# A change to a kernel

A Trainium2 kernel in raw Bass for eight cores. Each change is traced through the code before it is run; then its result is given, and at the end why.

## The inputs

From the reference program:

~~~python
kernel_name = 'mk_seq_preln_d1_jaxref_2048_43f538'
~~~

The reference program's inputs, by name, type and shape, before any split over the cores:

~~~text
L0_attn_x: float32 [4, 2048, 2048]
L0_attn_w_dq: float32 [2048, 768]
L0_attn_g_q: float32 [768]
L0_attn_w_uq: float32 [768, 3072]
L0_attn_w_dkv: float32 [2048, 512]
L0_attn_w_kr: float32 [2048, 64]
L0_attn_g_kv: float32 [512]
L0_attn_w_uk: float32 [512, 2048]
L0_attn_w_uv: float32 [512, 2048]
L0_attn_w_o: float32 [2048, 2048]
L0_ffn_wq_gate: int32 [5632, 2048]
L0_ffn_s_gate: float32 [5632]
L0_ffn_wq_up: int32 [5632, 2048]
L0_ffn_s_up: float32 [5632]
L0_ffn_wq_down: int32 [2048, 5632]
L0_ffn_s_down: float32 [2048]
~~~

## The kernel

This version passes the check below. Parts that the changes do not touch are left out, as marked.

~~~python
import math
import numpy as np
import ml_dtypes
import concourse.bass as bass
import concourse.mybir as mybir
from concourse.bass_utils import run_bass_kernel_spmd
F32 = mybir.dt.float32
BF16 = mybir.dt.bfloat16
I32 = mybir.dt.int32
AF = mybir.ActivationFunctionType
ALU = mybir.AluOpType
AX = mybir.AxisListType
S = 2048
DM = 2048
H = 16
NOPE = 128
RD = 64
VD = 128
QL = 768
KVL = 512
HID = 5632
NQ = 1024
NT = 16
SCALE = float(1.0 / math.sqrt(192.0))
LN_EPS = 1e-5
RMS_EPS = 1e-6
MAGIC = 8388608.0
NH = HID // 128
TOP = 229344
BASE = TOP - 200 * 1024
STG = 4
RING = 12
AHEAD = 8
SLOTS = 11
PIECES = 4 * NH
UNITS = 24
NU = H * UNITS
KRING = 3
LOOK = 2
LAG = 3
PRING = 6
ORDER = ((0, 0), (0, 1), (0, 2), (0, 3), (0, 4), (1, 0), (0, 5), (1, 1), (0, 6), (1, 2), (0, 7), (1, 3),
         (1, 8), (1, 9), (1, 10), (1, 11), (1, 4), (1, 12), (1, 5), (1, 13), (1, 6), (1, 14), (1, 7), (1, 15))
FIRST = (0, 5)
LAST = (10, 23)
KEY_STEPS = (2, 7, 12, 17)
NORM_STEPS = (20, 21, 22, 23)
BOUND_STEP = 8
TURN_STEPS = (16, 30)
ROOT_BITS = float(0x1FBD1DF5)
C_HI = 6.28125
C_MID = float(np.float32(2 * np.pi - C_HI))
C_LO = float(np.float64(2 * np.pi) - np.float64(C_HI) - np.float64(np.float32(C_MID)))
INV2PI = float(1.0 / (2 * np.pi))
LOG1E4_32 = float(np.log(10000.0) / 32.0)
class Count:
    def __init__(self, nc, name, table):
        self.guard = nc.semaphore(name)
        self.h = self.guard.__enter__()
        self.name, self.table, self.n = name, table, 0
    def up(self, *key, by=1):
        self.n += by
        self.table[(self.name,) + key] = self.n
        return self.h, by
    def dma(self, *key):
        return self.up(*key, by=16)
    def also(self, *key):
        self.table[(self.name,) + key] = self.n
    def at(self, *key):
        return self.h, self.table.get((self.name,) + key, 1)
    def now(self):
        return self.h, self.n
class Alloc:
    def __init__(self, nc):
        self.nc = nc
        self.guards = {}
        self.order = {}
        self.k = 0
    def put(self, name, g):
        t = g.__enter__()
        self.guards[name] = g
        self.order[name] = self.k
        self.k += 1
        return t
    def sb(self, name, shape, dt, side=None):
        return self.put(name, self.nc.sbuf_tensor("%s__%d" % (name, self.k), shape, dt, side=side))
    def ps(self, name, shape, dt=F32):
        return self.put(name, self.nc.psum_tensor("%s__%d" % (name, self.k), shape, dt))
    def free(self, *names):
        for name in sorted(names, key=lambda n: -self.order[n]):
            self.guards.pop(name).__exit__(None, None, None)
            self.order.pop(name)
class Mem:
    pass
def dram(nc):
    d = Mem()
    def inp(name, shape, dt=F32):
        return nc.dram_tensor(name, shape, dt, kind="ExternalInput").ap()
    d.x_own = inp("x_own", [NQ, DM])
    d.x_oth = inp("x_oth", [NQ, DM])
    d.pos = inp("pos", [128, NT])
    d.second = inp("second", [128, 1])
    d.w_kvr = inp("w_kvr", [128, 16, KVL + RD])
    d.w_cq = inp("w_cq", [128, 16, QL])
    d.g_q_b = inp("g_q_b", [128, QL])
    d.g_kv_b = inp("g_kv_b", [128, KVL])
    d.w_uq_pe = inp("w_uq_pe", [128, 6, 1024])
    d.w_uq_no = inp("w_uq_no", [2, 128, 6, 1024])
    d.w_uk = inp("w_uk", [4, 128, 4, 512])
    d.w_uv = inp("w_uv", [128, 4, H * VD])
    d.w_o = inp("w_o", [H * VD, DM])
    d.wg = inp("wg", [NH, 128, DM], I32)
    d.s_gate_t = inp("s_gate_t", [128, NH])
    d.wu = inp("wu", [NH, 128, DM], I32)
    d.s_up_t = inp("s_up_t", [128, NH])
    d.wd = inp("wd", [4, 11, 128, 2048], I32)
    d.s_down_b = inp("s_down_b", [128, DM])
    d.y_out = nc.dram_tensor("y", [NQ, DM], F32, kind="ExternalOutput").ap()
    d.x1_scr = nc.dram_tensor("x1_scr", [NQ, DM], F32, kind="Internal").ap()
    return d
def memory(nc):
    al, m = Alloc(nc), Mem()
    m.al = al
    sb, ps = al.sb, al.ps
    def at(name, shape, dt, kb):
        return nc.alloc_sbuf_tensor_at(name, shape, dt, offset=BASE + int(kb * 1024))
    m.iden = sb("iden", [128, 128], BF16)
    m.pick = sb("pick", [128, 255], BF16)
    m.mask = sb("mask", [128, 128], BF16)
    m.ones16 = sb("ones16", [64, 16], BF16)
    m.rec = [sb("rec%d" % i, [128, 2, 2], F32) for i in range(2)]
    m.epsln = sb("epsln", [128, 1], F32)
    m.epsrms = sb("epsrms", [128, 1], F32)
    m.sgate_c = sb("sgate_c", [128, NH], F32)
    m.sup_c = sb("sup_c", [128, NH], F32)
    m.pos = sb("pos", [128, NT], F32)
    m.second = sb("second", [128, 1], F32)
    m.invf = sb("invf", [128, 32], F32)
    m.invfr = sb("invfr", [128, 32], F32)
    m.st = [sb("st%d" % i, [128, 32], F32) for i in range(3)]
    m.st2 = [sb("st2%d" % i, [128, 32], F32) for i in range(2)]
    m.rs = [sb("rs%d" % i, [128, 8], F32) for i in range(2)]
    m.warm = sb("warm", [128, 1], F32)
    m.qs = sb("qs", [128, 8, 16], BF16)
    m.qsf = sb("qsf", [128, 2, 16], F32)
    m.kmx = sb("kmx", [128, 32], F32)
    m.ra = sb("ra", [128, 4, 32], F32)
    m.kvn = [at("kvn%d" % i, [128, KVL + RD], BF16, -2.75 + 1.125 * i) for i in range(2)]
    m.x = [at("x%d" % i, [128, DM], F32, 8 * i if i < 4 else 140 + 8 * (i - 4)) for i in range(6)]
    m.ta, m.tk, m.t1, m.t2 = [at("trig%d" % i, [128, NT, 32], F32, 32 + 2 * i) for i in range(4)]
    m.cqn = [at("cqn%d" % i, [128, QL], BF16, 156 + 1.5 * i) for i in range(2)]
    m.gq = at("gq", [128, QL], F32, 159)
    m.idif = at("idif", [128, 128], F32, 46)
    m.mdif = at("mdif", [128, 64], F32, 46.5)
    m.v = at("v", [128, H, 16, VD + 1], BF16, -0.5)
    m.wo_sb = at("wo_sb", [128, 16, DM], BF16, 0)
    m.kvT = at("kvT", [128, 4, S], BF16, 64)
    m.kpe = at("kpe", [65, S], BF16, 80)
    m.cqT = at("cqT", [128, 6, NQ], BF16, 84)
    m.cos = at("cos", [128, NT, 32], F32, 96)
    m.sin = at("sin", [128, NT, 32], F32, 98)
    m.wcq = at("wcq", [128, 16, QL], BF16, 100)
    m.wq = [at("wq%d" % i, [128, 6, 1024], BF16, 100 + 12 * i) for i in range(3)]
    m.wuv = at("wuv", [128, 4, H * VD], BF16, 124)
    m.h = [at("h%d" % i, [128, DM], BF16, 164 + 4 * i) for i in range(2)]
    m.hT = [at("hT%d" % i, [128, 16, 128], BF16, 172 + 4 * i) for i in range(2)]
    m.gkv = at("gkv", [128, KVL], F32, 198)
    m.wkvr = at("wkvr", [128, 16, KVL + RD], BF16, 180)
    m.qa = at("qa", [128, 32, 32], F32, 152)
    m.qb = at("qb", [128, 32, 32], F32, 156)
    m.qr = [at("qr%d" % i, [128, H, 2, 32], BF16, 160 + 2 * i) for i in range(2)]
    m.qrs = [at("qrs%d" % i, [128, H, RD], BF16, 164 + 2 * i) for i in range(2)]
    m.qsq = [at("qsq%d" % i, [128, 512], BF16, 96 + 2 * i) for i in range(2)]
    m.q = at("q", [128, H, NQ], BF16, 136)
    m.qpe = at("qpe", [65, H, NQ], BF16, 168)
    m.kno = [at("kno%d" % i, [128, S], BF16, 108 + 4 * i if i < 2 else 88) for i in range(KRING)]
    m.pen = at("pen", [128, 512], F32, 116)
    m.sums = at("sums", [128, 512], F32, 118)
    m.bnd = at("bnd", [16, NQ], BF16, -2.5)
# ... lines 180 to 186 left out
    m.x1t = [at("x1t%d" % i, [128, DM], F32, 64 + 8 * i) for i in range(2)]
    m.h2 = [at("h2%d" % i, [128, DM], BF16, 192 + 4 * i) for i in range(2)]
    m.xc = [at("xc%d" % i, [128, 8, 512], BF16, 80 + 8 * i) for i in range(7)]
    m.stg = [at("stg%d" % i, [128, 1024], I32, 168 + 4 * i) for i in range(STG)]
    m.b12 = at("b12", [128, 1024], BF16, 184)
# ... lines 192 to 222 left out
    al.free("ps_cx0", "ps_f", "ps_s2", "ps_s1", "ps_s0", "ps_cx1")
    m.ps_t2 = ps("ps_t2", [128, 16, 128], BF16)
    m.ps_o = [ps("ps_o%d" % i, [128, 512]) for i in range(6)]
    al.free("ps_t2", *["ps_o%d" % i for i in range(6)])
    m.ps_m = [None] * 8
    for i in (6, 7, 0, 1, 2, 3, 4, 5):
# ... lines 229 to 237 left out
        def c(name):
            self.every.append(Count(nc, name, table))
            return self.every[-1]
# ... lines 241 to 256 left out
    def leave(self):
        for c in reversed(self.every):
            c.guard.__exit__(None, None, None)
def x_slot(n):
    return n % 4 if n < 8 else 4 + n % 2
def kv_bank(m, n):
    return m.ps_v[0] if n < 8 and n % 2 else m.ps_kv
def turned_count(s, n):
    return s.act if n < 8 else s.dve
def head_of(u):
    return u // UNITS
def slot_of(u):
    return ORDER[u % UNITS][0]
def block_of(u):
    return ORDER[u % UNITS][1]
def first_of(u):
    return u % UNITS in FIRST
def last_of(u):
    return u % UNITS in LAST
def pass_of(u):
    return 2 * head_of(u) + slot_of(u)
def last_unit(p):
    return p // 2 * UNITS + LAST[p % 2]
def is_masked(u):
    return slot_of(u) == 0 or block_of(u) >= 8
def start_of(u):
    return 64 * (block_of(u) % 8) if is_masked(u) else 0
def ready(s, u):
    return s.pool.at("masked", u) if is_masked(u) else s.act.at("exp", u)
def key_step(i):
    return KEY_STEPS.index(i % UNITS) if head_of(i) < H - LOOK and i % UNITS in KEY_STEPS else None
def norm_step(i):
    return NORM_STEPS.index(i % UNITS) if head_of(i) < H - LOOK and i % UNITS in NORM_STEPS else None
def turn_step(i):
    if i % UNITS == TURN_STEPS[0]:
        return 2 * head_of(i)
    if i >= UNITS and i % UNITS == TURN_STEPS[1] - UNITS:
        return 2 * head_of(i) - 1
    return None
PEN, KEYS, NORMS = range(3)
TASKS = []
# ... lines 298 to 302 left out
TASK_HEAD = H - len(TASKS) // 2
def task_event(j):
    kind, h, n = TASKS[j]
    return {PEN: ("pe sums", n), KEYS: ("k", h, n), NORMS: ("k sums", h)}[kind]
def sync_program(e, d, m, s):
    def rows(n):
        src = d.x_oth if n < 8 else d.x_own
        e.dma_start(out=m.x[x_slot(n)][:, :], in_=src[(n % 8) * 128:(n % 8 + 1) * 128, :]).then_inc(*s.x_in[x_slot(n)].dma(n))
# ... lines 311 to 328 left out
def gpsimd_program(e, d, m, s):
# ... lines 330 to 350 left out
    for t in range(8):
        b = t % 2
        e.wait_ge(*s.dve.at("q products", t))
        if t >= 2:
            e.wait_ge(*s.pe.at("q turned", t - 2))
            e.wait_ge(*s.act.at("q pe squares", t - 2))
        e.tensor_tensor(m.qr[b][:, :, 0, :], qa[:, :, 0, :], qb[:, :, 1, :], ALU.subtract).then_inc(*pool.up("q lower", t))
        e.tensor_tensor(m.qr[b][:, :, 1, :], qa[:, :, 1, :], qb[:, :, 0, :], ALU.add).then_inc(*pool.up("q rotated", t))
    def key_weights(g):
        e.dma_start(out=m.wuk[g % 2][:, :, :], in_=d.w_uk[g, :, :, :]).then_inc(*s.wuk_in[g % 2].dma(g))
# ... lines 361 to 371 left out
    def out_rows(c):
        e.dma_start(out=m.wo_sb[:, c, :], in_=d.w_o[c * 128:(c + 1) * 128, :]).then_inc(*s.wo_in[c].dma("o"))
# ... lines 374 to 392 left out
def tensor_program(t, d, m, s):
    pe = s.pe
    def turn(n):
        t.wait_ge(*s.act.at("h", n))
        if n == 0:
            t.wait_ge(*s.dve.at("identity"))
        else:
            t.wait_ge(*s.dve.at("hT", n - 1))
            t.wait_ge(*s.act.at("hT", n - 1))
        for c in range(16):
            i = t.transpose(m.ps_h[:, c, :], m.h[n % 2][:, c * 128:(c + 1) * 128], m.iden[:, :])
            if c in (7, 15):
                i.then_inc(*pe.up("turned", n, c // 8))
    def project_kv(n):
        t.wait_ge(*s.dve.at("hT", n))
        t.wait_ge(*s.act.at("hT", n))
        if n >= 2:
            t.wait_ge(*s.dve.at("kv", n - 2 if n < 9 else n - 1))
        for c in range(16):
            if n == 0 and c % 4 == 0:
                t.wait_ge(*s.wkvr_in[c // 4].at("kvr"))
            i = t.matmul(kv_bank(m, n)[:, :], m.hT[n % 2][:, c, :], m.wkvr[:, c, 0:KVL], start=(c == 0), stop=(c == 15))
        i.then_inc(*pe.up("kv", n))
    def project_rest(n):
# ... lines 417 to 419 left out
        if n >= 8:
            if n > 8:
                t.wait_ge(*s.dve.at("cq", n - 1))
            for c in range(16):
                if n == 8 and c % 4 == 0:
                    t.wait_ge(*s.wcq_in[c // 4].at("cq"))
                t.matmul(m.ps_cq[:, 0:512], hT[:, c, :], m.wcq[:, c, 0:512], start=(c == 0), stop=(c == 15))
# ... lines 427 to 430 left out
    def turn_kv(n):
        t.wait_ge(*s.dve.at("kv", n))
        t.wait_ge(*s.dve.at("k rotated", n))
        if n > 8:
            t.wait_ge(*s.dve.at("cqT", n - 1))
        elif n:
            t.wait_ge(*s.act.at("kvT", n - 1))
        for c in range(4):
            t.transpose(m.ps_t[:, c, :], m.kvn[n % 2][:, c * 128:(c + 1) * 128], m.iden[:, :])
        t.transpose(m.ps_t[0:64, 4, :], m.kvn[n % 2][:, KVL:KVL + RD], m.iden[:, :]).then_inc(*pe.up("kv turned", n))
    def turn_cq(n):
        t.wait_ge(*s.dve.at("cq", n))
        t.wait_ge(*s.dve.at("kvT", n))
        for c in range(6):
            i = t.transpose(m.ps_t[:, c, :], m.cqn[n % 2][:, c * 128:(c + 1) * 128], m.iden[:, :])
        i.then_inc(*pe.up("cq turned", n))
    def values(pair, part):
        t.wait_ge(*s.dve.at("kvT", 8 + pair))
# ... lines 449 to 484 left out
    def rotated_part(n):
# ... lines 486 to 492 left out
        for c in range(6):
            for half in range(2):
                i = t.matmul(qp[:, half * 512:(half + 1) * 512], m.cqT[:, c, n * 128:(n + 1) * 128],
                             m.wq[0][:, c, half * 512:(half + 1) * 512], start=(c == 0), stop=(c == 5))
        i.then_inc(*pe.up("q pe", n))
    def turn_queries(n):
        t.wait_ge(*s.pool.at("q rotated", n))
        if n:
            t.wait_ge(*s.act.at("q pe", n - 1))
        rows = m.qr[n % 2][:, :, :, :].rearrange("p h two f -> p h (two f)")
        for h in range(H):
            i = t.transpose(m.ps_qt[:, h, :], rows[:, h, :], m.iden[:, :])
        i.then_inc(*pe.up("q turned", n))
    def query_half(h, n):
            if h % 8 == 0 and n == 0:
                t.wait_ge(*s.wq_in[1 + h // 8].at("no", h // 8))
            j = 2 * h + n
# ... lines 510 to 525 left out
    def query_norms(h):
        if h == 8:
            t.wait_ge(*s.act.at("q length", 0))
        for n in range(2):
            t.wait_ge(*s.act.at("q squares", h, n))
            t.matmul(m.ps_nq[:, n * 512:(n + 1) * 512], m.pick[:, 127 - h:255 - h], m.qsq[n][:, :],
                     start=(h % 8 == 0), stop=(h % 8 == 7)).then_inc(*pe.up("q norms", h, n))
    def rotated_norms(g):
        t.wait_ge(*s.dve.at("q pe sums", 7))
        for n in range(8):
            t.matmul(m.ps_nq[0:16, n * 128:(n + 1) * 128], m.qs[:, n, :], m.iden[:, :], start=False, stop=False)
    def project_keys(h, n, out):
        g = h // 4
        if h % 4 == 0 and n == 0:
            t.wait_ge(*s.wuk_in[g % 2].at(g))
        for c in range(4):
            i = t.matmul(out, m.wuk[g % 2][:, c, (h % 4) * 128:(h % 4 + 1) * 128], m.kvT[:, c, n * 512:(n + 1) * 512],
                         start=(c == 0), stop=(c == 3))
        i.then_inc(*pe.up("k", h, n))
    def key_norms(h, n, out, squares):
        t.wait_ge(*s.dve.at("k squares", h, n))
        r = 127 - 32 * n - h
        t.matmul(out, m.pick[:, r:r + 128], squares, start=(n == 0), stop=(n == 3)).then_inc(*pe.up("k norms", h, n))
# ... lines 549 to 583 left out
    for i in range(NU + LAG):
# ... lines 585 to 622 left out
        for j in range(a0 // 128, 4):
            i_mm = t.matmul(m.ps_cx[b][:, j // 2, j % 2 * (VD + 1):(j % 2 + 1) * (VD + 1)], m.p[:, u % PRING, j * 128:(j + 1) * 128],
                            m.v[:, h, kc, :], start=first_of(u) and j % 2 == 0, stop=last_of(u) and j == 3,
                            skip_group_check=True)
        i_mm.then_inc(*pe.up("values", u))
    tensor_second(t, d, m, s)
def turn_context(t, m, s, p):
    t.wait_ge(*s.dve.at("ctx rows", p))
    for j in range(4):
        c = 256 * (j // 2 * 4 + 3) + j % 2 * 128
        i = t.transpose(m.ps_cx[p % 2][:, :, :].rearrange("p b c -> p (b c)").bitcast(BF16)[:, c:c + 128],
                        m.cxn[p % 2][:, j * 128:(j + 1) * 128], m.iden[:, :])
    i.then_inc(*s.pe.up("ctx turned", p))
def vector_program(v, d, m, s):
    dve = s.dve
    def after():
        v.wait_ge(*dve.now())
# ... lines 640 to 679 left out
    def turned_left(n):
        v.wait_ge(*s.pe.at("turned", n, 0))
        if n >= 2:
            v.wait_ge(*s.pe.at("projected", n - 2))
        v.tensor_copy(m.hT[n % 2][:, 0:8, :], m.ps_h[:, 0:8, :]).then_inc(*dve.up("hT", n))
    def kv_rows(n):
        rs = m.rs[n % 2]
        v.wait_ge(*s.act.at("kv dev", n))
        v.reciprocal(rs[:, 4:5], rs[:, 2:3]).then_inc(*dve.up("kv rdev", n))
        after()
        if n >= 2:
            v.wait_ge(*s.pe.at("kv turned", n - 2))
        v.scalar_tensor_tensor(m.kvn[n % 2][:, 0:KVL], kv_bank(m, n)[:, :], rs[:, 4:5], m.gkv[:, :],
                               ALU.mult, ALU.mult).then_inc(*dve.up("kv", n))
    def rotate_key(n):
        v.wait_ge(*(s.act.at("cq dev", n) if n >= 8 else s.pe.at("projected", n)))
        kr = m.ps_cq[:, QL:QL + RD].rearrange("p (two f) -> p two f", two=2)
        v.tensor_tensor(m.ra[:, 0:2, :], kr, m.cos[:, n, :].unsqueeze(1).to_broadcast([128, 2, 32]), ALU.mult).then_inc(*dve.up("k cos", n))
        v.tensor_tensor(m.ra[:, 2:4, :], kr, m.sin[:, n, :].unsqueeze(1).to_broadcast([128, 2, 32]), ALU.mult).then_inc(*dve.up("k sin", n))
        after()
        v.tensor_sub(m.kvn[n % 2][:, KVL:KVL + 32], m.ra[:, 0, :], m.ra[:, 3, :]).then_inc(*dve.up("k lower", n))
        v.tensor_add(m.kvn[n % 2][:, KVL + 32:KVL + 64], m.ra[:, 1, :], m.ra[:, 2, :]).then_inc(*dve.up("k rotated", n))
    def cq_rows(n):
        rs = m.rs[n % 2]
        v.reciprocal(rs[:, 5:6], rs[:, 3:4]).then_inc(*dve.up("cq rdev", n))
        after()
        if n >= 10:
            v.wait_ge(*s.pe.at("cq turned", n - 2))
        v.scalar_tensor_tensor(m.cqn[n % 2][:, :], m.ps_cq[:, 0:QL], rs[:, 5:6], m.gq[:, :],
                               ALU.mult, ALU.mult).then_inc(*dve.up("cq", n))
    def cq_columns(n):
        v.wait_ge(*s.pe.at("cq turned", n))
        v.tensor_copy(m.cqT[:, :, (n - 8) * 128:(n - 7) * 128], m.ps_t[:, 0:6, :]).then_inc(*dve.up("cqT", n))
    def value_rows(n):
        kc, hg = n // 4, n % 4
        v.wait_ge(*s.pe.at("v", n))
        v.tensor_copy(m.v[:, hg * 4:(hg + 1) * 4, kc, 0:VD], m.ps_v[0][:, :].rearrange("p (h f) -> p h f", h=4)).then_inc(*dve.up("v", n))
# ... lines 717 to 720 left out
    v.wait_ge(*s.act.at("trig"))
    v.tensor_mul(m.tk[:, :, :], m.tk[:, :, :], m.t2[:, :, :]).then_inc(*dve.up("half sine"))
    after()
    v.tensor_scalar(m.tk[:, :, :], m.tk[:, :, :], 2.0, None, ALU.mult).then_inc(*dve.up("sine 2"))
    v.tensor_scalar(m.t2[:, :, :], m.t1[:, :, :], -2.0, 1.0, ALU.mult, ALU.add).then_inc(*dve.up("cosine 2"))
    after()
    v.tensor_mul(m.t1[:, :, :], m.tk[:, :, :], m.t2[:, :, :]).then_inc(*dve.up("half sine 4"))
    after()
    v.tensor_mul(m.t2[:, :, :], m.tk[:, :, :], m.tk[:, :, :]).then_inc(*dve.up("sine 2 squared"))
# ... lines 730 to 769 left out
    def query_sums(n):
        v.wait_ge(*s.act.at("q pe squares", n))
        v.reduce_sum(m.qsf[:, n % 2, :], m.qrs[n % 2][:, :, :], AX.X).then_inc(*dve.up("q pe sums of", n))
        after()
        v.tensor_copy(m.qs[:, n, :], m.qsf[:, n % 2, :]).then_inc(*dve.up("q pe sums", n))
    def query_rows(h):
        v.wait_ge(*s.pe.at("q", 2 * h))
        v.tensor_copy(m.q[:, h, 0:512], m.ps_q[0 if h < 8 else (2 * h) % 4][:, :]).then_inc(*dve.up("q", 2 * h))
# ... lines 778 to 789 left out
    def key_rows(h, n, ps):
        v.wait_ge(*s.pe.at("k", h, n))
        v.tensor_copy(m.kno[h % KRING][:, n * 512:(n + 1) * 512], ps).then_inc(*dve.up("k", h, n))
    def key_squares(h, n, out):
        after()
        v.tensor_tensor(out, m.kno[h % KRING][:, n * 512:(n + 1) * 512], m.kno[h % KRING][:, n * 512:(n + 1) * 512],
                        ALU.mult).then_inc(*dve.up("k squares", h, n))
    def key_sums(h, ps):
        v.wait_ge(*s.pe.at("k norms", h, 3))
        v.wait_ge(*dve.at("pe sums", 3))
        v.tensor_tensor(m.sums[:, :], ps, m.pen[:, :], ALU.add).then_inc(*dve.up("k sums", h))
    def key_max(h):
        after()
        v.reduce_max(m.kmx[:, 0:1], m.sums[:, :], AX.X).then_inc(*dve.up("k max", h, 0))
        after()
        for n in range(1, 4):
            v.tensor_copy(m.kmx[0:16, n:n + 1], m.kmx[32 * n:32 * n + 16, 0:1]).then_inc(*dve.up("k max", h, n))
# ... lines 807 to 845 left out
    def normalise(p):
        v.wait_ge(*s.pe.at("values", last_unit(p)))
        cx = m.ps_cx[p % 2][:, :, 0:2 * (VD + 1)].rearrange("p b (t c) -> p b t c", c=VD + 1)
        v.reciprocal(m.rec[p % 2][:, :, :], cx[:, :, :, VD]).then_inc(*dve.up("one over sum", p))
        after()
        if p >= 2:
            v.wait_ge(*s.pe.at("ctx turned", p - 2))
        v.tensor_tensor(m.cxn[p % 2][:, :].rearrange("p (b t c) -> p b t c", b=2, t=2), cx[:, :, :, 0:VD],
                        m.rec[p % 2][:, :, :].unsqueeze(3).to_broadcast([128, 2, 2, VD]), ALU.mult).then_inc(*dve.up("ctx rows", p))
    def context_columns(p):
        h, sl = p // 2, p % 2
        v.wait_ge(*s.pe.at("ctx turned", p))
        v.tensor_copy(m.q[:, h, sl * 512:(sl + 1) * 512].rearrange("p (b c) -> p b c", b=2),
                      m.ps_cx[sl][:, :, :].rearrange("p b c -> p (b c)").bitcast(BF16).rearrange("p (b c) -> p b c", b=2)[:, :, 768:1024]
                      ).then_inc(*dve.up("ctx", p))
    for i in range(NU + LAG):
# ... lines 862 to 866 left out
        if n is not None:
            key_rows(hk, n, m.ps_f[:, :])
        if i >= LAG and last_of(i - LAG):
            normalise(pass_of(i - LAG))
        if n is not None:
            key_squares(hk, n, m.ksq[n][:, :])
        n = norm_step(i)
        if n == 3:
            key_sums(hk, m.ps_f[:, :])
        if i % UNITS == BOUND_STEP and LOOK < hk <= H:
            key_max(hk - 1)
            bound(hk - 1)
    context_columns(2 * H - 1)
    vector_second(v, d, m, s)
def kv_columns(copy, e, m, s, count, n):
    off, c0 = (64, n * 256) if n < 8 else (0, (n - 8) * 256)
    e.wait_ge(*s.pe.at("kv turned", n))
    copy(m.kvT[:, :, c0:c0 + 256].rearrange("p c (b k) -> p c b k", b=2)[:, :, :, off:off + 64],
         m.ps_t[:, 0:4, :].rearrange("p c (b k) -> p c b k", b=2)).then_inc(*count.up("kvT rows", n))
    copy(m.kpe[0:64, c0:c0 + 256].rearrange("p (b k) -> p b k", b=2)[:, :, off:off + 64],
         m.ps_t[0:64, 4, :].rearrange("p (b k) -> p b k", b=2)).then_inc(*count.up("kvT", n))
def scalar_program(a, d, m, s):
    act = s.act
    def after():
        a.wait_ge(*act.now())
# ... lines 892 to 895 left out
    def deviation(n):
        st = m.st[n % 3]
        a.wait_ge(*s.dve.at("var", n))
        a.activation(st[:, 26:27], st[:, 25:26], AF.Sqrt, bias=m.epsln[:, 0:1]).then_inc(*act.up("dev", n))
    def normalise(n):
        st = m.st[n % 3]
        a.wait_ge(*s.dve.at("shift", n))
        if n >= 2:
            a.wait_ge(*s.pe.at("turned", n - 2, 1))
        a.activation(m.h[n % 2][:, :], m.x[x_slot(n)][:, :], AF.Identity, bias=st[:, 28:29], scale=st[:, 27:28]).then_inc(*act.up("h", n))
    def turned_right(n):
        a.wait_ge(*s.pe.at("turned", n, 1))
        if n >= 2:
            a.wait_ge(*s.pe.at("projected", n - 2))
        a.activation(m.hT[n % 2][:, 8:16, :], m.ps_h[:, 8:16, :], AF.Copy).then_inc(*act.up("hT", n))
    def copy(out, in_):
        return a.activation(out, in_, AF.Copy)
    def kv_root(n):
        rs = m.rs[n % 2]
        a.wait_ge(*s.pe.at("kv", n))
        if n >= 2:
            a.wait_ge(*s.pe.at("kv turned", n - 2))
        a.activation(m.kvn[n % 2][:, 0:KVL], kv_bank(m, n)[:, :], AF.Square, accum_out=rs[:, 0:1]).then_inc(*act.up("kv squares", n))
        after()
        a.activation(rs[:, 2:3], rs[:, 0:1], AF.Sqrt, scale=1.0 / KVL, bias=m.epsrms[:, 0:1]).then_inc(*act.up("kv dev", n))
    def cq_root(n):
        rs = m.rs[n % 2]
        a.wait_ge(*s.pe.at("projected", n))
        if n >= 10:
            a.wait_ge(*s.pe.at("cq turned", n - 2))
        a.activation(m.cqn[n % 2][:, :], m.ps_cq[:, 0:QL], AF.Square, accum_out=rs[:, 1:2]).then_inc(*act.up("cq squares", n))
        after()
        a.activation(rs[:, 3:4], rs[:, 1:2], AF.Sqrt, scale=1.0 / QL, bias=m.epsrms[:, 0:1]).then_inc(*act.up("cq dev", n))
    def value_rows(n):
        kc, hg = n // 4, n % 4
        a.wait_ge(*s.pe.at("v", n))
        a.activation(m.v[:, hg * 4:(hg + 1) * 4, kc, 0:VD], m.ps_v[1][:, :].rearrange("p (h f) -> p h f", h=4), AF.Copy).then_inc(*act.up("v", n))
# ... lines 933 to 966 left out
    def rotated_squares(n):
        a.wait_ge(*s.pool.at("q rotated", n))
        if n >= 2:
            a.wait_ge(*s.dve.at("q pe sums", n - 2))
        a.activation(m.qrs[n % 2][:, :, :], m.qr[n % 2][:, :, :, :].rearrange("p h two f -> p h (two f)"),
                     AF.Square).then_inc(*act.up("q pe squares", n))
    def rotated_columns(n):
        a.wait_ge(*s.pe.at("q turned", n))
        a.activation(m.qpe[0:64, :, n * 128:(n + 1) * 128], m.ps_qt[:, :, :], AF.Copy).then_inc(*act.up("q pe", n))
    def query_rows(h):
        a.wait_ge(*s.pe.at("q", 2 * h + 1))
        a.activation(m.q[:, h, 512:1024], m.ps_q[1 if h < 8 else (2 * h + 1) % 4][:, :], AF.Copy).then_inc(*act.up("q", 2 * h + 1))
        for n in (1, 0):
            if n:
                after()
            else:
                a.wait_ge(*s.dve.at("q", 2 * h))
            if h:
                a.wait_ge(*s.pe.at("q norms", h - 1, n))
            a.activation(m.qsq[n][:, :], m.q[:, h, n * 512:(n + 1) * 512], AF.Square).then_inc(*act.up("q squares", h, n))
# ... lines 987 to 995 left out
    def rotated_key_squares(n):
        a.activation(m.kpe_sq[:, n * 512:(n + 1) * 512], m.kpe[0:64, n * 512:(n + 1) * 512], AF.Square).then_inc(*act.up("k pe squares", n))
# ... lines 998 to 1016 left out
BLOCKS = ((1, 1), (0, 1), (0, 0), (1, 0))
B22, B12, B11, B21 = range(4)
M5, M3, M1, M2, M4, M6, M7 = range(7)
NM = NH
OUT = {"c12": (0, 1), "c21": (1, 0), "c22": (1, 1), "c11": (0, 0)}
BANKS_Y = (4, 5, 6, 7, 2, 3, 0, 1)
def piece_cast(s, n):
    return s.act if n < PIECES else s.dve
def slot(m, i, r):
    return m.wc[(7 * i + r) % SLOTS]
def product_bank(m, i, r):
    return m.ps_m[(5 * i + {M6: M3, M7: M1}.get(r, r)) % 8]
def sync_second(e, d, m, s):
    def weights(n):
        if n == 0:
            e.wait_ge(*s.pe.at("values", NU - 1))
        if n >= STG:
            e.wait_ge(*piece_cast(s, n - STG).at("cast", n - STG))
        if n < PIECES:
            i, (a, b) = n // 4, BLOCKS[n % 4]
            src = (d.wu if i % 2 else d.wg)[i // 2 * 2 + b, :, a * 1024:(a + 1) * 1024]
        else:
            t, half = (n - PIECES) // 2, (n - PIECES) % 2
            src = d.wd[t // 11, t % 11, :, half * 1024:(half + 1) * 1024]
        e.dma_start(out=m.stg[n % STG][:, :], in_=src).then_inc(*s.stg_in[n % STG].dma(n))
    for tt in range(8):
# ... lines 1043 to 1053 left out
def gpsimd_second(e, d, m, s):
    for tt in range(8):
# ... lines 1056 to 1058 left out
    e.wait_ge(*s.x1_out[1].at(7))
    e.wait_ge(*s.pe.at("m", NM - 1, M7))
    e.dma_start(out=m.sdbc[:, :], in_=d.s_down_b).then_inc(*s.s_down_in.dma("s_down"))
    for ds in range(4):
        for tt in range(8):
            i = ds * 8 + tt
            b = i % 4
            if i >= 4:
# ... lines 1067 to 1069 left out
            e.dma_start(out=m.x1r[b][:, :],
                        in_=d.x1_scr[tt * 128:(tt + 1) * 128, ds * 512:(ds + 1) * 512]).then_inc(*s.x1_in[b].dma(i))
    for i in range(28, 32):
        b = i % 4
        e.wait_ge(*s.dve.at("y", i))
        e.dma_start(out=d.y_out[(i % 8) * 128:(i % 8 + 1) * 128, 1536:2048], in_=m.y1[b][:, :]).then_inc(*s.y_out[b].dma(i))
    for i in range(28, 32):
        e.wait_ge(*s.y_out[i % 4].at(i))
def o_bank(tt, ds):
    return (tt * 4 + ds) % 6
def tensor_second(t, d, m, s):
    pe = s.pe
    def turn(tt):
        t.wait_ge(*s.act.at("ln2 h left", tt))
        if tt:
            t.wait_ge(*s.dve.at("left read", tt - 1))
            t.wait_ge(*s.act.at("right", tt - 1))
        for c in range(16):
            if c == 8:
                t.wait_ge(*s.act.at("ln2 h", tt))
            i = t.transpose(m.ps_t2[:, c, :], m.h2[tt % 2][:, c * 128:(c + 1) * 128], m.iden[:, :])
            if c in (7, 15):
                i.then_inc(*pe.up("h2 turned", tt, c // 8))
    def out_part(n, c):
        tt, ds = n // 4, n % 4
        return t.matmul(m.ps_o[n % 6][:, :], m.q[:, c, tt * 128:(tt + 1) * 128],
                        m.wo_sb[:, c, ds * 512:(ds + 1) * 512], start=(c == 0), stop=(c == 15))
    for n in range(6):
        if n == 4:
            t.wait_ge(*s.dve.at("ctx", 2 * H - 2))
        if n == 0:
            t.wait_ge(*s.dve.at("ctx", 2 * 13))
        for c in range(14):
            if n == 0:
                t.wait_ge(*s.wo_in[c].at("o"))
            out_part(n, c)
    turn_context(t, m, s, 2 * H - 1)
    for n in range(6):
        for c in (14, 15):
            if n == 0:
                t.wait_ge(*s.dve.at("ctx", 2 * c))
                t.wait_ge(*s.wo_in[c].at("o"))
            i = out_part(n, c)
        i.then_inc(*pe.up("o", n // 4, n % 4))
    t.wait_ge(*s.dve.at("ctx", 2 * H - 1))
    for n in range(6, 32):
        t.wait_ge(*s.dve.at("x1", (n - 6) // 4, (n - 6) % 4))
        for c in range(16):
            i = out_part(n, c)
        i.then_inc(*pe.up("o", n // 4, n % 4))
        if n == 7 or n > 7 and n % 4 == 1:
            turn(n // 4 - 1)
    def product(i, r):
        if r in (M5, M2):
            t.wait_ge(*s.act.at("cast", 4 * i + (B22 if r == M5 else B11)))
        else:
            t.wait_ge(*s.dve.at("mix", i, r))
        n = 5 * i + r - 8
        if r == M6:
            t.wait_ge(*s.dve.at("c12", i))
        elif r == M7:
            t.wait_ge(*s.dve.at("c22 part", i))
        elif n >= 0:
            if n % 5 == M5:
                t.wait_ge(*s.act.at("c5", n // 5))
            elif n % 5 == M3:
                t.wait_ge(*s.dve.at("c22", n // 5))
            elif n % 5 == M1:
                t.wait_ge(*s.dve.at("c11", n // 5))
            elif n % 5 == M2:
                t.wait_ge(*s.act.at("c2", n // 5))
            else:
                t.wait_ge(*s.dve.at("c21", n // 5))
        fresh = r not in (M6, M7)
        for c in range(8):
            j = t.matmul(product_bank(m, i, r)[:, :], slot(m, i, r)[:, c * 128:(c + 1) * 128], m.xc[r][:, c, :],
                         start=(fresh and c == 0), stop=(c == 7), skip_group_check=not fresh)
        j.then_inc(*pe.up("m", i, r))
    t.wait_ge(*s.dve.at("x1", 7, 3))
    t.wait_ge(*s.dve.at("tok sum", 3))
    product(0, M5)
    product(0, M3)
    turn(7)
    t.wait_ge(*s.dve.at("cross sum", 7))
    product(0, M1)
    t.wait_ge(*s.dve.at("left read", 7))
    product(0, M2)
    t.wait_ge(*s.act.at("right", 7))
    product(0, M4)
    product(0, M6)
    t.wait_ge(*s.dve.at("cross less", 7))
    product(0, M7)
    for i in range(1, NM):
        product(i, M5)
        product(i, M3)
        product(i, M1)
        product(i, M2)
        product(i, M4)
        product(i, M6)
        product(i, M7)
    for ds in range(4):
        g0 = PIECES + ds * 22
        def part(s0, s1, tt):
            for sec in range(s0, s1):
                for j in range(2):
                    hc = sec * 2 + j
                    i = t.matmul(m.ps_y[BANKS_Y[tt]][:, :], m.act[hc][:, tt * 128:(tt + 1) * 128],
                                 m.ring[(g0 - PIECES + sec) % RING][:, j * 512:(j + 1) * 512], start=(hc == 0), stop=(hc == NH - 1))
            return i
        for sec in range(4):
            t.wait_ge(*s.dve.at("cast", g0 + sec))
        for tt in range(8):
            if ds:
                t.wait_ge(*s.dve.at("y", (ds - 1) * 8 + tt))
            elif tt == 0:
                t.wait_ge(*s.dve.at("c11", NM - 2))
            elif tt == 3:
                t.wait_ge(*s.act.at("c5", NM - 1))
            elif tt == 4:
                t.wait_ge(*s.act.at("c2", NM - 1))
            elif tt == 5:
                t.wait_ge(*s.dve.at("c21", NM - 1))
            elif tt == 6:
                t.wait_ge(*s.dve.at("c22", NM - 1))
            elif tt == 7:
                t.wait_ge(*s.dve.at("c11", NM - 1))
            i = part(0, 4, tt)
        i.then_inc(*pe.up("used", g0))
        for sec in range(1, 4):
            pe.also("used", g0 + sec)
        for sec in range(4, 18):
            t.wait_ge(*s.dve.at("cast", g0 + sec))
            for j in range(2):
                hc = sec * 2 + j
                for tt in range(8):
                    i = t.matmul(m.ps_y[BANKS_Y[tt]][:, :], m.act[hc][:, tt * 128:(tt + 1) * 128],
                                 m.ring[(g0 - PIECES + sec) % RING][:, j * 512:(j + 1) * 512], start=False, stop=False)
            i.then_inc(*pe.up("used", g0 + sec))
        for sec in range(18, 22):
            t.wait_ge(*s.dve.at("cast", g0 + sec))
        if ds == 0:
            t.wait_ge(*s.dve.at("act", NM - 1, "c11"))
        for tt in range(8):
            part(18, 22, tt).then_inc(*pe.up("y", ds * 8 + tt))
        for sec in range(18, 22):
            pe.also("used", g0 + sec)
def vector_second(v, d, m, s):
    dve = s.dve
    def after():
        v.wait_ge(*dve.now())
    def cast(n):
        j = n - PIECES
        v.wait_ge(*s.stg_in[n % STG].at(n))
        if j >= RING:
            v.wait_ge(*s.pe.at("used", n - RING))
        else:
            v.wait_ge(*s.pe.at("m", NM - 1, (M5, M3, M1)[j // 4]))
        v.tensor_scalar(m.ring[j % RING][:, :], m.stg[n % STG][:, :], -128.0, None, ALU.add).then_inc(*dve.up("cast", n))
    def left_first(tt):
        half, cols = tt // 4, slice(tt % 4 * 128, (tt % 4 + 1) * 128)
        turned, x11 = m.ps_t2[:, 0:8, :], m.xc[M3][:, :, cols]
        v.wait_ge(*s.pe.at("h2 turned", tt, 0))
        if half == 0:
            v.tensor_copy(x11, turned).then_inc(*dve.up("left read", tt))
        else:
            v.tensor_sub(m.xc[M6][:, :, cols], turned, x11).then_inc(*dve.up("left less", tt))
    def left_rest(tt):
        half, cols = tt // 4, slice(tt % 4 * 128, (tt % 4 + 1) * 128)
        turned = m.ps_t2[:, 0:8, :]
        x11, x22, less = m.xc[M3][:, :, cols], m.xc[M4][:, :, cols], m.xc[M7][:, :, cols]
        v.wait_ge(*s.act.at("right", tt))
        if half == 0:
            v.wait_ge(*dve.at("left read", tt))
            v.tensor_add(m.xc[M5][:, :, cols], x11, less).then_inc(*dve.up("tok sum", tt))
            return
        v.tensor_add(m.xc[M1][:, :, cols], x11, x22).then_inc(*dve.up("cross sum", tt))
        v.tensor_add(m.xc[M2][:, :, cols], turned, x22).then_inc(*dve.up("left read", tt))
        v.tensor_sub(less, less, x22).then_inc(*dve.up("cross less", tt))
    def blend(i, r):
        if i >= NM:
            return
        b11, b22 = slot(m, i, M2), slot(m, i, M5)
        x, y, op, casts = {M3: (m.b12, b22, ALU.subtract, (B22, B12)), M1: (b11, b22, ALU.add, (B22, B11)),
                           M4: (m.b21, b11, ALU.subtract, (B11, B21)), M6: (b11, m.b12, ALU.add, (B12, B11)),
                           M7: (m.b21, b22, ALU.add, (B22, B21))}[r]
        v.wait_ge(*s.act.at("cast", 4 * i + casts[1]))
        n = 7 * i + r - SLOTS
        if n >= 0:
            v.wait_ge(*s.pe.at("m", n // 7, n % 7))
        elif r >= 2:
            v.wait_ge(*s.pe.at("o", 7, 3))
            if r >= 6 or i:
                v.wait_ge(*s.pe.at("h2 turned", 7, 1))
        v.tensor_tensor(slot(m, i, r)[:, :], x[:, :], y[:, :], op).then_inc(*dve.up("mix", i, r))
    def gated(i, which, c):
        if i % 2 == 0:
            return
        a, b = OUT[which]
        hc = i // 2 * 2 + b
        after()
        v.wait_ge(*s.act.at("silu", i - 1, which))
        v.scalar_tensor_tensor(m.act[hc][:, a * 512:(a + 1) * 512], c[:, :], m.sup_c[:, hc:hc + 1],
                               m.gate[:, b, a * 512:(a + 1) * 512], ALU.mult, ALU.mult).then_inc(*dve.up("act", i, which))
    for tt in range(8):
        b = tt % 2
        st = m.st2[b]
        for ds in range(4):
            v.wait_ge(*s.pe.at("o", tt, ds))
            if ds == 0:
                v.wait_ge(*s.xr_in[b].at("ln2", tt))
            xp = m.x1t[b][:, ds * 512:(ds + 1) * 512]
            v.tensor_add(xp, m.ps_o[o_bank(tt, ds)][:, :], xp).then_inc(*dve.up("x1", tt, ds))
            v.wait_ge(*dve.now())
            v.bn_stats(st[:, ds * 6:(ds + 1) * 6], xp).then_inc(*dve.up("x1 stats", tt, ds))
            if tt >= 2 and ds == 2:
                left_first(tt - 1)
                left_rest(tt - 1)
        v.wait_ge(*dve.now())
        v.bn_aggr(st[:, 24:26], st[:, 0:24]).then_inc(*dve.up("ln2 var", tt))
        if tt == 1:
            left_first(0)
        v.wait_ge(*s.act.at("ln2 dev", tt))
        v.reciprocal(st[:, 27:28], st[:, 26:27]).then_inc(*dve.up("ln2 rdev", tt))
        v.wait_ge(*dve.now())
        v.tensor_scalar(st[:, 28:29], st[:, 24:25], st[:, 27:28], -1.0, ALU.mult, ALU.mult).then_inc(*dve.up("ln2 shift", tt))
        if tt == 1:
            left_rest(0)
        if tt == 4:
            blend(0, M3)
    left_first(7)
    blend(0, M1)
    left_rest(7)
    blend(0, M4)
    blend(0, M6)
    blend(0, M7)
    for i in range(NM):
        c5 = m.c5[i % 2]
        v.wait_ge(*s.pe.at("m", i, M3))
        v.wait_ge(*s.act.at("c5", i))
        if i >= 2 and i % 2:
            v.wait_ge(*s.act.at("silu", i - 1, "c12"))
        v.tensor_add(m.c3[:, :], product_bank(m, i, M3)[:, :], c5[:, :]).then_inc(*dve.up("c12", i))
        blend(i + 1, M3)
        blend(i + 1, M1)
        if i == NM - 1:
            cast(PIECES)
            cast(PIECES + 1)
        gated(i, "c12", m.c3)
        v.wait_ge(*s.act.at("c2", i))
        if i % 2:
            v.wait_ge(*s.act.at("silu", i - 1, "c22"))
        v.tensor_sub(m.c1[:, :], product_bank(m, i, M1)[:, :], m.c2[:, :]).then_inc(*dve.up("c22 part", i))
        blend(i + 1, M4)
        if i == NM - 1:
            cast(PIECES + 2)
            cast(PIECES + 3)
        v.wait_ge(*s.pe.at("m", i, M4))
        v.tensor_sub(c5[:, :], product_bank(m, i, M4)[:, :], c5[:, :]).then_inc(*dve.up("c11 part", i))
        v.tensor_add(m.c2[:, :], product_bank(m, i, M4)[:, :], m.c2[:, :]).then_inc(*dve.up("c21", i))
        gated(i, "c21", m.c2)
        blend(i + 1, M6)
        if i == NM - 1:
            cast(PIECES + 4)
            cast(PIECES + 5)
        v.wait_ge(*s.pe.at("m", i, M6))
        v.wait_ge(*dve.at("c22 part", i))
        v.tensor_add(m.c1[:, :], product_bank(m, i, M6)[:, :], m.c1[:, :]).then_inc(*dve.up("c22", i))
        gated(i, "c22", m.c1)
        blend(i + 1, M7)
        v.wait_ge(*s.pe.at("m", i, M7))
        v.wait_ge(*dve.at("c11 part", i))
        v.tensor_add(c5[:, :], product_bank(m, i, M7)[:, :], c5[:, :]).then_inc(*dve.up("c11", i))
        gated(i, "c11", c5)
    cast(PIECES + 6)
    cast(PIECES + 7)
    v.wait_ge(*s.s_down_in.at("s_down"))
    for ds in range(4):
        for sec in range(22):
            n = PIECES + ds * 22 + sec + AHEAD
            if n < PIECES + 88:
                cast(n)
        for tt in range(8):
            i = ds * 8 + tt
            b = i % 4
            v.wait_ge(*s.pe.at("y", i))
            if i >= 4:
                v.wait_ge(*s.y_out[b].at(i - 4))
            v.tensor_mul(m.y1[b][:, :], m.ps_y[BANKS_Y[tt]][:, :], m.sdbc[:, ds * 512:(ds + 1) * 512]).then_inc(*dve.up("scaled", i))
            v.wait_ge(*s.x1_in[b].at(i))
            v.wait_ge(*dve.now())
            v.tensor_add(m.y1[b][:, :], m.y1[b][:, :], m.x1r[b][:, :]).then_inc(*dve.up("y", i))
def scalar_second(a, d, m, s):
    act = s.act
    def right(tt):
        a.wait_ge(*s.pe.at("h2 turned", tt, 1))
        out = m.xc[M7] if tt < 4 else m.xc[M4]
        a.activation(out[:, :, tt % 4 * 128:(tt % 4 + 1) * 128], m.ps_t2[:, 8:16, :], AF.Copy).then_inc(*act.up("right", tt))
    def cast(i, j):
        if i >= NM:
            return
        n = 4 * i + j
        a.wait_ge(*s.stg_in[n % STG].at(n))
        if j == B12:
            out = m.b12
            if i:
                a.wait_ge(*s.dve.at("mix", i - 1, M6))
        elif j == B21:
            out = m.b21
            if i:
                a.wait_ge(*s.dve.at("mix", i - 1, M7))
        else:
            r = M5 if j == B22 else M2
            out = slot(m, i, r)
            k = 7 * i + r - SLOTS
            if k >= 0:
                a.wait_ge(*s.pe.at("m", k // 7, k % 7))
                if k % 7 == M2:
                    a.wait_ge(*s.dve.at("mix", k // 7, M6))
            elif i:
                a.wait_ge(*s.pe.at("h2 turned", 7, 1))
            elif r == M2:
                a.wait_ge(*s.pe.at("o", 7, 3))
        a.activation(out[:, :], m.stg[n % STG][:, :], AF.Copy, bias=-128.0).then_inc(*act.up("cast", n))
    def silu(i, which, c):
        if i % 2:
            return
        ta, b = OUT[which]
        a.wait_ge(*s.dve.at(which, i))
        if i:
            a.wait_ge(*s.dve.at("act", i - 1, which))
        a.activation(m.gate[:, b, ta * 512:(ta + 1) * 512], c[:, :], AF.Silu,
                     scale=m.sgate_c[:, i + b:i + b + 1]).then_inc(*act.up("silu", i, which))
    for tt in range(8):
        b = tt % 2
        st = m.st2[b]
        if tt >= 2:
            right(tt - 1)
        a.wait_ge(*s.dve.at("ln2 var", tt))
        a.activation(st[:, 26:27], st[:, 25:26], AF.Sqrt, bias=m.epsln[:, 0:1]).then_inc(*act.up("ln2 dev", tt))
        a.wait_ge(*s.dve.at("ln2 shift", tt))
        if tt >= 2:
            a.wait_ge(*s.pe.at("h2 turned", tt - 2, 1))
        a.activation(m.h2[b][:, 0:1024], m.x1t[b][:, 0:1024], AF.Identity, bias=st[:, 28:29],
                     scale=st[:, 27:28]).then_inc(*act.up("ln2 h left", tt))
        a.activation(m.h2[b][:, 1024:2048], m.x1t[b][:, 1024:2048], AF.Identity, bias=st[:, 28:29],
                     scale=st[:, 27:28]).then_inc(*act.up("ln2 h", tt))
        if tt == 1:
            right(0)
        if tt in (2, 3):
            cast(0, tt - 2)
    cast(0, B11)
    right(7)
    cast(0, B21)
    for i in range(NM):
        c5 = m.c5[i % 2]
        a.wait_ge(*s.pe.at("m", i, M5))
        if i >= 2 and i % 2:
            a.wait_ge(*s.dve.at("act", i - 2, "c11"))
        elif i >= 2:
            a.wait_ge(*act.at("silu", i - 2, "c11"))
        else:
            a.wait_ge(*s.x1_out[0].at(6))
            a.wait_ge(*s.x1_out[1].at(7))
        a.activation(c5[:, :], product_bank(m, i, M5)[:, :], AF.Copy).then_inc(*act.up("c5", i))
        cast(i + 1, B22)
        cast(i + 1, B12)
        cast(i + 1, B11)
        silu(i, "c12", m.c3)
        cast(i + 1, B21)
        a.wait_ge(*s.pe.at("m", i, M2))
        if i and i % 2 == 0:
            a.wait_ge(*s.dve.at("act", i - 1, "c21"))
        elif i:
            a.wait_ge(*act.at("silu", i - 1, "c21"))
        a.activation(m.c2[:, :], product_bank(m, i, M2)[:, :], AF.Copy).then_inc(*act.up("c2", i))
        silu(i, "c21", m.c2)
        silu(i, "c22", m.c1)
        silu(i, "c11", c5)
def lay_out(table):
    nc = bass.Bass("TRN2", target_bir_lowering=False)
    d, m, s = dram(nc), memory(nc), Signals(nc, table)
    with nc.Block() as block:
        block.sync(lambda e: sync_program(e, d, m, s))
        block.tensor(lambda e: tensor_program(e, d, m, s))
        block.vector(lambda e: vector_program(e, d, m, s))
        block.scalar(lambda e: scalar_program(e, d, m, s))
        block.gpsimd(lambda e: gpsimd_program(e, d, m, s))
    s.leave()
    return nc
def build_nc():
    table = {}
    lay_out(table)
    return lay_out(table)
def up_tiles(w):
    w = np.asarray(w, dtype=np.int32).reshape(NH, 128, 16, 128)
    return np.ascontiguousarray(w.transpose(0, 3, 2, 1)).reshape(NH, 128, DM)
def down_tiles(w):
    w = np.asarray(w, dtype=np.int32).reshape(4, 512, 11, 4, 128)
    return np.ascontiguousarray(w.transpose(0, 2, 4, 3, 1)).reshape(4, 11, 128, 2048)
_cache = {}
def kernel(**inputs):
    f = lambda k: np.ascontiguousarray(np.asarray(inputs[k], dtype=np.float32))
    rows_of = lambda k, c: np.ascontiguousarray(k.reshape(c, 128, -1).transpose(1, 0, 2))
    wide = lambda k: np.ascontiguousarray(np.broadcast_to(f(k).reshape(1, -1), (128, f(k).size)))
    x = f("L0_attn_x")
    w_uq = f("L0_attn_w_uq").reshape(QL, H, NOPE + RD)
    w_kr = f("L0_attn_w_kr")
    w = {
        "w_kvr": rows_of(np.concatenate([f("L0_attn_w_dkv"), w_kr], axis=1), 16),
        "w_cq": rows_of(f("L0_attn_w_dq"), 16),
        "w_uq_pe": rows_of(np.ascontiguousarray(w_uq[:, :, NOPE:]).reshape(QL, H * RD), 6),
        "w_uq_no": np.stack([rows_of(np.ascontiguousarray(w_uq[:, i * 8:(i + 1) * 8, :NOPE]).reshape(QL, 1024), 6) for i in range(2)]),
        "w_uk": np.stack([rows_of(f("L0_attn_w_uk")[:, i * 512:(i + 1) * 512], 4) for i in range(4)]),
        "w_uv": rows_of(f("L0_attn_w_uv"), 4),
        "w_o": f("L0_attn_w_o"),
        "g_q_b": wide("L0_attn_g_q"),
        "g_kv_b": wide("L0_attn_g_kv"),
        "s_gate_t": np.ascontiguousarray(f("L0_ffn_s_gate").reshape(44, 128).T),
        "s_up_t": np.ascontiguousarray(f("L0_ffn_s_up").reshape(44, 128).T),
        "s_down_b": wide("L0_ffn_s_down"),
        "wg": up_tiles(inputs["L0_ffn_wq_gate"]),
        "wu": up_tiles(inputs["L0_ffn_wq_up"]),
        "wd": down_tiles(inputs["L0_ffn_wq_down"]),
    }
    if "nc" not in _cache:
        _cache["nc"] = build_nc()
# ... lines 1496 to 1499 left out
    for core in range(8):
        b, half = core // 2, core % 2
        own, oth = strips[:, half, :].reshape(-1), strips[:, 1 - half, :].reshape(-1)
        sels.append((b, own))
        m = dict(w)
        m["x_own"] = np.ascontiguousarray(x[b][own])
        m["x_oth"] = np.ascontiguousarray(x[b][oth])
        m["pos"] = np.ascontiguousarray(np.concatenate([oth, own]).reshape(NT, 128).T.astype(np.float32))
        m["second"] = np.full((128, 1), half, dtype=np.float32)
        in_maps.append(m)
    res = run_bass_kernel_spmd(nc, in_maps, core_ids=list(range(8)))
    y = np.empty((4, S, DM), dtype=np.float32)
    for core in range(8):
# ... lines 1513 to 1516 left out
~~~

## The check

Each version is built for the chip and then run in the instruction-level simulator with its race detector on. The run must end, and the outputs must be finite and agree with the reference within bounds. A version can fail by a data race, a semaphore race, a deadlock, NaN or inf, wrong values, a read of memory that it has not written, or a refusal by the build. The simulator fills memory that was never written with NaN and refuses most reads of bytes that still belong to an earlier tile.

## Change 1, to the kernel above

~~~diff
--- before.py
+++ after.py
@@ -46,7 +46,7 @@
 KEY_STEPS = (2, 7, 12, 17)
 NORM_STEPS = (20, 21, 22, 23)
 BOUND_STEP = 8
-TURN_STEPS = (16, 30)
+TURN_STEPS = (19, 30)
 ROOT_BITS = float(0x1FBD1DF5)
 C_HI = 6.28125
 C_MID = float(np.float32(2 * np.pi - C_HI))
@@ -1225,25 +1225,22 @@
         else:
             v.wait_ge(*s.pe.at("m", NM - 1, (M5, M3, M1)[j // 4]))
         v.tensor_scalar(m.ring[j % RING][:, :], m.stg[n % STG][:, :], -128.0, None, ALU.add).then_inc(*dve.up("cast", n))
-    def left_first(tt):
+    def combine(tt):
         half, cols = tt // 4, slice(tt % 4 * 128, (tt % 4 + 1) * 128)
-        turned, x11 = m.ps_t2[:, 0:8, :], m.xc[M3][:, :, cols]
+        upper, lower = m.ps_t2[:, 0:8, :], m.ps_t2[:, 8:16, :]
+        x11, x22, less = m.xc[M3][:, :, cols], m.xc[M4][:, :, cols], m.xc[M7][:, :, cols]
         v.wait_ge(*s.pe.at("h2 turned", tt, 0))
         if half == 0:
-            v.tensor_copy(x11, turned).then_inc(*dve.up("left read", tt))
-        else:
-            v.tensor_sub(m.xc[M6][:, :, cols], turned, x11).then_inc(*dve.up("left less", tt))
-    def left_rest(tt):
-        half, cols = tt // 4, slice(tt % 4 * 128, (tt % 4 + 1) * 128)
-        turned = m.ps_t2[:, 0:8, :]
-        x11, x22, less = m.xc[M3][:, :, cols], m.xc[M4][:, :, cols], m.xc[M7][:, :, cols]
-        v.wait_ge(*s.act.at("right", tt))
-        if half == 0:
+            v.tensor_copy(x11, upper).then_inc(*dve.up("left read", tt))
+            v.wait_ge(*s.act.at("right", tt))
             v.wait_ge(*dve.at("left read", tt))
             v.tensor_add(m.xc[M5][:, :, cols], x11, less).then_inc(*dve.up("tok sum", tt))
             return
-        v.tensor_add(m.xc[M1][:, :, cols], x11, x22).then_inc(*dve.up("cross sum", tt))
-        v.tensor_add(m.xc[M2][:, :, cols], turned, x22).then_inc(*dve.up("left read", tt))
+        v.tensor_sub(m.xc[M6][:, :, cols], upper, x11).then_inc(*dve.up("left less", tt))
+        v.wait_ge(*s.pe.at("h2 turned", tt, 1))
+        v.tensor_add(m.xc[M1][:, :, cols], lower, x11).then_inc(*dve.up("cross sum", tt))
+        v.wait_ge(*s.act.at("right", tt))
+        v.tensor_add(m.xc[M2][:, :, cols], upper, x22).then_inc(*dve.up("left read", tt))
         v.tensor_sub(less, less, x22).then_inc(*dve.up("cross less", tt))
     def blend(i, r):
         if i >= NM:
@@ -1281,24 +1278,20 @@
             v.tensor_add(xp, m.ps_o[o_bank(tt, ds)][:, :], xp).then_inc(*dve.up("x1", tt, ds))
             v.wait_ge(*dve.now())
             v.bn_stats(st[:, ds * 6:(ds + 1) * 6], xp).then_inc(*dve.up("x1 stats", tt, ds))
-            if tt >= 2 and ds == 2:
-                left_first(tt - 1)
-                left_rest(tt - 1)
+            if tt >= 2 and ds == 1:
+                combine(tt - 1)
         v.wait_ge(*dve.now())
         v.bn_aggr(st[:, 24:26], st[:, 0:24]).then_inc(*dve.up("ln2 var", tt))
-        if tt == 1:
-            left_first(0)
         v.wait_ge(*s.act.at("ln2 dev", tt))
         v.reciprocal(st[:, 27:28], st[:, 26:27]).then_inc(*dve.up("ln2 rdev", tt))
         v.wait_ge(*dve.now())
         v.tensor_scalar(st[:, 28:29], st[:, 24:25], st[:, 27:28], -1.0, ALU.mult, ALU.mult).then_inc(*dve.up("ln2 shift", tt))
         if tt == 1:
-            left_rest(0)
+            combine(0)
         if tt == 4:
             blend(0, M3)
-    left_first(7)
     blend(0, M1)
-    left_rest(7)
+    combine(7)
     blend(0, M4)
     blend(0, M6)
     blend(0, M7)
~~~

### Trace

1. Hunks in diff order.
- `TURN_STEPS` goes from `(16, 30)` to `(19, 30)`. It moves the step at which `turn_step` names the slot-0 pass, whose transposes go into `m.ps_cx[0]`.
- `left_first` and `left_rest` merge into `combine(tt)`. It touches `ps_t2` as `upper` (0:8) and `lower` (8:16), `xc[M1..M7]`, and the events "left read", "tok sum", "left less", "cross sum" and "cross less".
- For `half == 1`, "cross sum" becomes `lower` + `x11` and is issued before the wait on `right`. A wait on "h2 turned", tt, 1 is added.
- The call for tt-1 moves from `ds == 2` to `ds == 1`. The first and last calls become `combine(0)` after "ln2 shift" and `combine(7)` after `blend(0, M1)`.

2. Does step 19 break the context turn? For head h the slot-0 last unit is 10, and `normalise` runs at i % 24 = 13. The new turn at 19 comes after it.
- The next slot-0 values begin at unit 24, issued at i = 27, again after 19.
- In the last head i = 360 + 19 = 379, below NU + LAG = 387, so pass 30 is still turned inside the loop. Pass 31 is turned explicitly in `tensor_second`.
- The transposes land in bf16 columns 768–1023 and 1792–2047, that is fp32 columns 384–511 of each bank. The sums use columns 0–257.
- `context_columns` writes `m.q` only after "ctx turned", which follows all the pass's values and therefore its scores.
- The calls inside both loops are left out (585–622 and 862–866), so their exact placement cannot be confirmed. Nothing printed conflicts.

3. Does the earlier call deadlock? At tt = 2, ds = 1 DVE has waited "o" (2, 1), which is n = 9.
- The tensor queue issues `turn(n // 4 - 1)` = `turn(1)` directly after n = 9. That needs "ln2 h" of 1, plus "left read" and "right" of 0.
- `combine(0)` was issued earlier on DVE, and `right(0)` on ACT after tt = 1's "ln2 h".
- Middle trip tt = 5: `turn(4)` follows n = 21, and `combine(4)` waits on it. ACT issues `right(4)` at the head of its tt = 5 trip, before its wait on "ln2 var" 5. No cycle.
- First trip: `combine(0)` follows "ln2 shift" 1. ACT needs that shift before `right(0)`, and `turn(0)` follows n = 7. This also closes.

4. Does `combine(7)` after `blend(0, M1)` stall? That blend waits on "cast" B11 and "o" (7, 3).
- ACT issues `cast(0, B11)` before `right(7)`, so the cast does not depend on `combine(7)`.
- The tensor queue issues `product(0, M5)`, `product(0, M3)` and `turn(7)` without needing it.
- `product(0, M1)` then waits on "cross sum" 7 and the M1 mix, both of which arrive.
- The address of `m.wc` is left out. The blend's own printed waits are unchanged; only its place relative to the half-turn wait moved.

5. Are the new values right? For tt ≥ 4, `right(tt)` copies `m.ps_t2[:, 8:16, :]` to `xc[M4]`, which is `x22`. So `lower + x11` names the same sum as `x11 + x22`, taken before the copy. The new instruction has one PSUM input and one SBUF input, legal on VectorE, with bf16 output in SBUF. `x11` was written by `combine(tt - 4)`, long before, with intervening DVE instructions and waits.

6. Is `lower` overwritten while being read? `turn(tt + 1)` waits on "left read" tt, whose increment is on the later `xc[M2]` add. The Trainium skill's PSUM page gives VectorE a strict FIFO queue, and the engine page says the next operation does not start until the pipe empties. The next transposes therefore follow the read of `lower`. For tt = 7, the products that reuse those banks are behind "cross sum" 7 or later waits. This concern goes no further.

7. Which banks do the two engines read? `m.ps_t2 = ps("ps_t2", [128, 16, 128], BF16)` is 16 × 128 × 2 = 4096 bytes per partition: two 2 KiB banks. Columns 0:8 are 2048 bytes, the first bank; 8:16 are the second. In the earlier version DVE read only the first bank and ACT only the second.

8. Does anything order DVE's new read of the second bank against ACT's? At tt = 4 the DVE lines are `v.wait_ge(*s.pe.at("h2 turned", tt, 1))` and then `tensor_add(..., lower, x11)`. The ACT lines are `a.wait_ge(*s.pe.at("h2 turned", tt, 1))` and then the Copy from `m.ps_t2[:, 8:16, :]`.
- Both are released by the same transpose increment.
- DVE's wait on "right" comes after its add. ACT has no wait on "cross sum" before its copy.
- Both cover 128 partitions, hence every quadrant of that bank.

9. Can two reads be harmless? The skill's PSUM page says they are not: ScalarE and VectorE accessing one bank and quadrant together raise a collision, reads against reads included, with wrong data returned. Timing gives no shelter. DVE may still be in "left less" over the first bank when ACT starts, but each read streams 1024 elements per partition and no wait separates them. The kernel shows the same concern in `rotate_key`, which waits on `s.act.at("cq dev", n)` when ACT also reads `ps_cq`.

10. How often does it occur? `half == 1` holds for tt = 4, 5, 6 and 7, so four unordered pairs. For tt = 0 to 3, `combine` reads only `upper`, and "tok sum" takes SBUF operands after `right`; those trips stay clean.

11. Weighing: step placement, deadlock, arithmetic and reuse of `ps_t2` close on printed lines, apart from the omitted loop bodies. The unordered DVE and ACT reads of the second `ps_t2` bank remain, first at tt = 4. The forecast is a PSUM bank conflict reported as a data race.

Verdict before the run: it fails with a data race (chance of passing: 7 in 100).

### Result

The version failed with a data race.

~~~text
PsumBankConflict: PSUM bank conflict (core 0): DVE READ(ps_t2__47) and the earlier Activation READ(ps_t2__47) both use PSUM bank 1, partitions 0-31, and nothing orders them: the earlier instruction is Activation instruction #624 and engine DVE is only synchronized with Activation instructions through #623.
Prior Instruction I-17232 : ACT Activation out=[dt.bfloat16@xc4_118_set:[[4096, 128], [512, 8], [1, 128]]] in=[dt.bfloat16@ps_t2__47_set+1024:[[2048, 128], [1, 1024]], 0, 1, 0] func=ActivationFunctionType.Copy  update:S[act_done]++1
Current Instruction I-13414 : DVE TensorTensor out=[dt.bfloat16@xc2_116_set:[[4096, 128], [512, 8], [1, 128]]] in=[dt.bfloat16@ps_t2__47_set+1024:[[2048, 128], [1, 1024]], dt.bfloat16@xc1_115_set:[[4096, 128], [512, 8], [1, 128]]] op=AluOpType.add  update:S[dve_done]++1
~~~

## Trying a fix

Steps 7 to 9 found this: PSUM bank 1 is `lower`, Activation #624 is `right(4)` writing `xc4`, and DVE's unordered read is "cross sum" writing `xc2`. A wait in `right` on "cross sum" for `tt >= 4` supplies the order and keeps the early add.

~~~diff
--- before.py
+++ after.py
@@ -1356,4 +1356,6 @@
     def right(tt):
         a.wait_ge(*s.pe.at("h2 turned", tt, 1))
+        if tt >= 4:
+            a.wait_ge(*s.dve.at("cross sum", tt))
         out = m.xc[M7] if tt < 4 else m.xc[M4]
         a.activation(out[:, :, tt % 4 * 128:(tt % 4 + 1) * 128], m.ps_t2[:, 8:16, :], AF.Copy).then_inc(*act.up("right", tt))
~~~

ACT's copy now starts after DVE's add in all four pairs, and the other reads of `ps_t2` use the first bank. The added risk is a cycle: "cross sum" needs only the turned halves and earlier DVE work, and `combine` waits on "right" afterwards. For tt = 7, `cast(0, B11)` precedes `right(7)`, so `blend(0, M1)` is released. Left-out lines and the moved turn step could still hide a second fault. Chance of passing: 90 in 100.

The patched version passed the check.

The pass confirms that ordering the two reads removes the conflict and brings no deadlock; the patched version was not run on a chip. The patch cures the fault. It gives up ACT's copy overlapping "left less" and the add; putting DVE's wait on "right" before the add would instead give up the early add. The forecast's "the other reads of `ps_t2` use the first bank" is false: `right(tt)` for tt = 0 to 3 reads the second.

## Why change 1 failed

The rule is in the message and on the Trainium skill's PSUM page: two engines' accesses to one bank and quadrant must be ordered, reads included. Before the change, "cross sum" was `x11 + x22`, an SBUF sum behind the wait on "right", so DVE did not read the second bank here. On a chip, an overlap raises PSUM_COLLISION and mostly returns wrong data.

The trace in hindsight. Steps 7 to 9 decided it. Step 6 leaves out the VectorE page's exception that an operation that is not held starts earlier. Step 2 leaned partly on left-out lines (585–622, 862–866); step 4 noted that the address of `m.wc` is not printed. The patched version keeps `TURN_STEPS = (19, 30)`, the call at `ds == 1` and `combine(7)` after `blend(0, M1)`, so in the simulator those doubts about the turn step, deadlock and values are settled. The runs showed no second fault. The message names one pair; the other three trips of step 10 follow from the same lines but were not reported separately.

To carry over. When a change adds a PSUM access, such as a VectorE operand moved from an SBUF copy to the PSUM source that ScalarE copies from, check that a wait orders it against every other engine's access to the same bank and quadrant, since two reads can collide too.
